# A change to a kernel

A Trainium2 kernel in raw Bass. Each change is traced through the code before it is run; then its result is given, and at the end why.

## The inputs

From the reference program:

~~~python
kernel_name = 'mk_adaln_d2_jaxref_r4_6aed17'
~~~

The reference program's inputs, by name, type and shape:

~~~text
L0_attn_x: float32 [4, 1024, 256]
L0_attn_ln_scale: float32 [256]
L0_attn_ln_bias: float32 [256]
L0_attn_W_hidden: float32 [256, 1024]
L0_attn_b_hidden: float32 [1024]
L0_attn_W_qk: float32 [256, 128]
L0_attn_b_qk: float32 [128]
L0_attn_os_weight: float32 [2, 128]
L0_attn_os_bias: float32 [2, 128]
L0_attn_W_out: float32 [512, 256]
L0_attn_b_out: float32 [256]
L0_ffn_router_w: float32 [256, 64]
L0_ffn_router_b: float32 [64]
L0_ffn_w1: float32 [64, 256, 64]
L0_ffn_b1: float32 [64, 64]
L0_ffn_w2: float32 [64, 64, 256]
L0_ffn_b2: float32 [64, 256]
L0_ffn_sw1: float32 [2, 256, 512]
L0_ffn_sb1: float32 [2, 512]
L0_ffn_sw2: float32 [2, 512, 256]
L0_ffn_sb2: float32 [2, 256]
L0_c: float32 [4, 256]
L0_wmod: float32 [256, 1536]
L1_attn_Wq: float32 [256, 256]
L1_attn_bq: float32 [256]
L1_attn_Wk: float32 [256, 256]
L1_attn_bk: float32 [256]
L1_attn_Wv: float32 [128, 256]
L1_attn_bv: float32 [128]
L1_attn_Wqv: float32 [512, 256]
L1_attn_bqv: float32 [512]
L1_attn_Ws: float32 [1, 48]
L1_attn_bs: float32 [1]
L1_attn_Wf: float32 [256, 256]
L1_attn_bf: float32 [256]
L1_attn_Wr1: float32 [512, 256]
L1_attn_br1: float32 [512]
L1_attn_Wr2: float32 [256, 512]
L1_attn_br2: float32 [256]
L1_attn_g1: float32 [256]
L1_attn_b1: float32 [256]
L1_attn_g2: float32 [256]
L1_attn_b2: float32 [256]
L1_ffn_W_r: float32 [256, 256]
L1_ffn_W_k: float32 [256, 256]
L1_ffn_W_v: float32 [256, 256]
L1_ffn_mu_r: float32 [256]
L1_ffn_mu_k: float32 [256]
L1_c: float32 [4, 256]
L1_wmod: float32 [256, 1536]
~~~

## The kernel

This version passes the check below. Parts that the changes do not touch are left out, as marked.

~~~python
from contextlib import ExitStack
import numpy as np
import concourse.bass as bass
from concourse import mybir
F32 = mybir.dt.float32
F32R = mybir.dt.float32r
BF16 = mybir.dt.bfloat16
ACT = mybir.ActivationFunctionType
ALU = mybir.AluOpType
X_AXIS = mybir.AxisListType.X
P = 128
DIM = 256
KT = DIM // P
BATCH, SEQ = 4, 1024
TILES = SEQ // P
CHUNK = 512
CT = CHUNK // P
CHUNKS = SEQ // CHUNK
TOKENS = BATCH * SEQ
EPS = 1e-5
SHIFT_A, SCALE_A, GATE_A, SHIFT_B, SCALE_B, GATE_B = range(6)
MOD = 6 * DIM
START = 1
# ... lines 24 to 27 left out
        self.engine, self.semaphore, self.n = engine, semaphore, 0
# ... lines 29 to 31 left out
    def wait(self, back=0):
# ... lines 33 to 37 left out
class Room:
    raised, retired = [], []
    def __init__(self, nc, ctx, name):
        self.nc, self.ctx, self.name, self.counters, self.raised_here = nc, ctx, name, [], []
    def sb(self, name, shape, dt=F32):
        return self.ctx.enter_context(self.nc.sbuf_tensor(f"{self.name}_{name}", list(shape), dt))
    def ps(self, name, shape, dt=F32):
        return self.ctx.enter_context(self.nc.psum_tensor(f"{self.name}_{name}", list(shape), dt))
    def sem(self, name):
        semaphore = self.ctx.enter_context(self.nc.semaphore(f"{self.name}_{name}"))
        assert semaphore.num not in Room.retired
        Room.raised.append(semaphore)
        self.raised_here.append(semaphore)
        return semaphore
    def counter(self, name):
        self.counters.append(self.sem(name))
# ... lines 54 to 61 stand in the diff
    kept_numbers = {semaphore.num for semaphore in kept}
# ... lines 63 to 71 left out
def product3(pe, out, weights, moving, first, last):
    (w_hi, w_lo), (m_hi, m_lo) = weights, moving
    pe.matmul(out, w_hi, m_hi, start=first, stop=False)
    pe.matmul(out, w_hi, m_lo, start=False, stop=False)
    return pe.matmul(out, w_lo, m_hi, start=False, stop=last)
def cut(pair, *index):
    return tuple(half[index] for half in pair)
# ... lines 79 to 81 left out
    def __init__(self, room, name, loads, weights, staging, identity=None):
# ... lines 83 to 111 left out
    def vector(self, vec, start=0, end=None):
# ... lines 113 to 123 left out
    def wait_weights(self, engine, count=None):
        engine.wait_ge(self.lo_done, count or len(self.weights))
# ... lines 126 to 135 left out
def stage_mod(nc, c_t, wmods, mod_d, mod_cols_d, x_in, ga, loading):
    LAYERS, PARTS = len(wmods), MOD // P
    with ExitStack() as ctx:
        room = Room(nc, ctx, "mod")
        c_raw, c_act = room.sb("c_raw", [P, KT, LAYERS * BATCH]), room.sb("c_act", [P, KT, LAYERS * BATCH])
        w = room.sb("w", [P, LAYERS, KT, MOD])
        cols = room.sb("cols", [P, LAYERS, PARTS, BATCH])
# ... lines 143 to 153 left out
        power_ready, var_ready, rstd_ready, x_used = (
            room.sem(n) for n in ("power_ready", "var_ready", "rstd_ready", "x_used"))
        x, rows, stats, moments, mod = ga.x_ln, ga.rows, ga.stats, ga.moments, ga.mod
        with nc.Block() as block:
# ... lines 158 to 210 left out
            def _(vec):
                step = Steps(vec, mod_step)
                def columns_of(layer):
                    vec.wait_ge(product_done, layer + 1)
                    vec.tensor_copy(cols[:, layer], cols_ps[layer][:]).then_inc(mod_step, step.one())
                    step.wait()
                    part = cols[:, layer].rearrange("p (w k) b -> p w (k b)", k=KT)
                    for which in (SCALE_A, SCALE_B):
                        vec.tensor_scalar(part[:, which], part[:, which], 1.0, None, ALU.add).then_inc(mod_step, step.one())
                    gates = [(part[:, which], sign[:, n]) for n, which in enumerate((GATE_A, GATE_B))]
                    for gate, s in gates:
                        vec.tensor_scalar(s, gate, 0.0, 2.0, ALU.is_ge, ALU.mult).then_inc(mod_step, step.one())
                    step.wait()
                    for gate, s in gates:
                        vec.scalar_tensor_tensor(gate, gate, -1.0, gate, ALU.mult, ALU.max).then_inc(mod_step, step.one())
                    step.wait()
                    for gate, s in gates:
                        vec.tensor_scalar(gate, gate, 0.25, None, ALU.max).then_inc(mod_step, step.one())
                    step.wait()
                    for n, (gate, s) in enumerate(gates):
                        vec.scalar_tensor_tensor(gate, s, -1.0, gate, ALU.add, ALU.mult).then_inc(
                            cols_ready if n else mod_step, 1 if n else step.one())
                    step.wait()
                    vec.wait_ge(cols_ready, layer + 1)
                    vec.tensor_copy(by_batch[:, layer].rearrange("p (b n) -> p n b", b=BATCH),
                                    cols[:, layer]).then_inc(by_batch_ready, 1)
                    vec.wait_ge(lines_full, layer + 1)
                    vec.tensor_copy(lines[:, layer], lines_ps[layer][:]).then_inc(lines_ready, 1)
# ... lines 239 to 244 left out
                def normalise(source, n, done):
                    vec.wait_ge(rstd_ready, n)
                    newton_rsqrt(vec, step, ga.rstd[:], ga.var[:], ga.scratch[:])
                    step.wait()
                    for t in range(TILES):
# ... lines 250 to 261 stand in the diff
                for which, op in ((SCALE_A, ALU.mult), (SHIFT_A, ALU.add)):
                    vec.tensor_tensor(rows[:], rows[:], mod[:, 0, which].unsqueeze(1).to_broadcast([P, TILES, DIM]),
                                      op).then_inc(mod_step, step.one())
                    step.wait()
# ... lines 266 to 271 stand in the diff
        self.nc, self.room = nc, Room(nc, ctx, "gw")
        sb = self.room.sb
        self.ident = sb("ident", [P, P])
        self.hidden = self.room.pair("hidden", [P, KT, w["W_hidden"].shape[1]])
        self.qk = self.room.pair("qk", [P, KT, P])
# ... lines 277 to 280 left out
        self.v_bias = sb("v_bias", [P, w["v_bias"].shape[0]])
# ... lines 282 to 298 left out
def stage_gated_attention(nc, x_in, x_out, w):
# ... lines 300 to 307 left out
    with ExitStack() as ctx:
        room = Room(nc, ctx, "ga")
        sb, sem = room.sb, room.counter
        ident, ln_col, gate_bias, qk_cols, v_bias, out_bias = (
            w.ident, w.ln_col, w.gate_bias, w.qk_cols, w.v_bias, w.out_bias)
# ... lines 313 to 317 left out
        xt = sb("xt", [P, 2, CHUNK])
        x_t = room.pair("x_t", [P, KT, SEQ])
# ... lines 320 to 334 left out
        x_ln_in, x_ln_used, x_res_in, x_stored = sem("x_ln_in"), sem("x_ln_used"), sem("x_res_in"), sem("x_stored")
        var_ready, rstd_ready, rows_ready = sem("var_ready"), sem("rstd_ready"), sem("rows_ready")
        gate_copied, marked = sem("gate_copied"), sem("marked")
        shared_full = sem("shared_full")
        xt_ready, x_t_ready = sem("xt_ready"), sem("x_t_ready")
        qk_ready, qk_split = sem("qk_ready"), sem("qk_split")
        gate_ready = sem("gate_ready")
        v_biased, v_hi_ready, v_ready = sem("v_biased"), sem("v_hi_ready"), sem("v_ready")
        score_full, relu_ready, attn_hi_ready, attn_ready = (
            sem("score_full"), sem("relu_ready"), sem("attn_hi_ready"), sem("attn_ready"))
        o_step = sem("o_step")
        og_scaled, og_hi_ready, og_ready = sem("og_scaled"), sem("og_hi_ready"), sem("og_ready")
        y_full1 = sem("y_full1")
        y_biased, y_gated, x_ready = [sem("y_biased0"), sem("y_biased1")], sem("y_gated"), sem("x_ready")
# ... lines 349 to 357 left out
        def shared_free(pe, trip, use):
# ... lines 359 to 367 left out
            elif u < V0:
                pe.wait_ge(gate_ready, at(trip, CHUNKS * HT, u - G0 + 1))
            elif u < Y0:
                pe.wait_ge(v_biased, at(trip, TILES, u - V0 + 1))
            else:
                pe.wait_ge(y_biased[0], at(trip, CT, u - Y0 + 1))
# ... lines 374 to 379 stand in the diff
                def trip_of(trip, first, last):
                    if not last:
                        sp.wait_ge(x_ln_used, at(trip, 1, 1))
                        sp.dma_start(x_ln[:], src_x[trip + 1]).then_inc(x_ln_in, 16)
                    if not first:
                        store(trip - 1, 1)
                    sp.wait_ge(x_stored, at(trip, 16 * CHUNKS, 0))
                    sp.dma_start(x_res[:], src_res[trip]).then_inc(x_res_in, 16)
                    store(trip, 0)
                trips(sp, trip_of)
                store(BATCH - 1, 1)
                sp.wait_ge(x_stored, at(BATCH, 16 * CHUNKS, 0))
            @block.gpsimd
            def _(pool):
                clear_retired(pool)
                def rsqrt(index, n):
                    pool.wait_ge(var_ready, at(index, 2, n))
                    pool.tensor_tensor(rstd[:], var[:], power[:], ALU.pow).then_inc(rstd_ready, 1)
                def gate_and_add(batch, c):
                    for t in range(CT):
                        n = c * CT + t
                        pool.wait_ge(y_biased[c], at(batch, CT, t + 1))
# ... lines 402 to 406 left out
                def trip_of(trip, first, last):
# ... lines 408 to 416 left out
                    pool.wait_ge(x_res_in, at(trip, 16, 16))
# ... lines 418 to 420 left out
                trips(pool, trip_of)
# ... lines 422 to 428 stand in the diff
                    pe.wait_ge(og_ready, at(batch, CHUNKS * HT, HT * (c + 1)))
                    for t in range(CT):
                        if c == 0:
                            shared_free(pe, trip, Y0 + t)
                        elif t >= 2:
                            pe.wait_ge(y_biased[1], at(batch, CT, t - 1))
# ... lines 435 to 443 left out
                def trip_of(trip, first, last):
# ... lines 445 to 490 left out
                    for s in range(STEPS):
# ... lines 492 to 496 left out
                        for m in range(HT):
                            if j == 0 and c > 0:
                                pe.wait_ge(og_scaled, at(trip, CHUNKS * HT, HT * (c - 1) + m + 1))
                            mm = product3(pe, o_ps[m][:], cut(v, slice(None), j, slice(m * P, (m + 1) * P)),
                                          cut(attn, slice(None), s % RING), j == 0, j == TILES - 1)
                        mm.then_inc(o_step, 1)
                        if s == TILES + 1:
                            project(trip, 0, trip)
                trips(pe, trip_of)
# ... lines 506 to 511 stand in the diff
                        act.wait_ge(shared_full, at(trip, USES, T0 + u + 1))
                        act.wait_ge(x_t_ready, at(trip, CHUNKS * KT, max(0, u - 1)))
                        for out in (xt[:, u % 2], x_t[0][:, k, c * CHUNK:(c + 1) * CHUNK]):
                            ins = act.activation(out, shared_ps[(T0 + u) % 2][:], ACT.Identity,
                                                 bias=ln_col[:, 1, k:k + 1], scale=ln_col[:, 0, k:k + 1])
                        ins.then_inc(xt_ready, 1)
                    for c in range(CHUNKS):
                        act.wait_ge(shared_full, at(trip, USES, QK0 + c + 1))
                        act.activation(qk_act[:, c], shared_ps[(QK0 + c) % 2][:], ACT.Silu,
                                       bias=qk_cols[:, 0:1]).then_inc(qk_ready, 1)
# ... lines 522 to 537 left out
                    for t in range(TILES):
                        act.wait_ge(v_biased, at(trip, TILES, t + 1))
                        for out in (v[0][:, t], v_tmp[:, t % 2]):
                            ins = act.activation(out, v_tmp[:, t % 2], ACT.Silu)
# ... lines 542 to 551 left out
                    round_og(1)
                trips(act, trip_of)
            @block.vector
            def _(vec):
                step = Steps(vec, vec_step)
                def normalise(index):
                    def statistics():
                        vec.wait_ge(x_ln_in, at(index, 16, 16))
# ... lines 560 to 570 left out
                    def modulate(t):
                        step.wait()
                        ins = vec.tensor_scalar(rows[:, t], x_ln[:, t], moments[:, t, 0:1], rstd[:, t:t + 1],
# ... lines 574 to 688 left out
        self.room = room = Room(nc, ctx, "pi")
        self.x, self.x_stored = room.sb("x", [P, CT, DIM]), room.counter("x_stored")
# ... lines 691 to 693 left out
        self.stat, self.cols = room.sb("stat", [P, TILES, 2]), room.sb("cols", [P, 4, KT])
def stage_experts(nc, x_in, x_out, h_d, stat_d, mod_d, mod_cols_d, weights_d, w, project, project_w):
# ... lines 696 to 705 left out
    with ExitStack() as ctx:
        room = Room(nc, ctx, "moe")
        sb, sem = room.sb, room.counter
        ident = sb("ident", [P, P])
# ... lines 710 to 718 left out
        SHIFT, SCALE, GATE = (n - SHIFT_B for n in (SHIFT_B, SCALE_B, GATE_B))
        columns = sb("columns", [P, 7, CT])
        var, rstd, scratch, power, row_max, row_sum, top_sum = (columns[:, n] for n in range(7))
        QUARTER, STAGED, GROUP = 1024, 3, 4
# ... lines 723 to 731 left out
        x, x_stored = project.x, project.x_stored
        rows = x
        logits, marked = (x[:, n].rearrange("p (t e) -> p t e", t=CT) for n in range(2))
# ... lines 735 to 742 left out
        xt = x[:].rearrange("p (k t) n -> p k (t n)", k=KT)
        x_t = [room.pair(f"x_t{n}", [P, KT, CHUNK]) for n in range(2)]
# ... lines 745 to 754 left out
        loading = Loading(room, "load", [(w_r[:], w["router_w"].rearrange("(k p) n -> p k n", p=P)), (b1[:], w["b1_cols"]), (shared_b2[:], w["sb2_cols"]),
                                         (router_b[:], w["router_b"].partition_broadcast(P)), (mod[:], mod_cols_d[:, 0, SHIFT_B * KT:])],
                          pieces, slots, ident[:])
# ... lines 758 to 761 left out
        var_ready, rstd_ready, rows_ready = sem("var_ready"), sem("rstd_ready"), sem("rows_ready")
        turned, xt_ready, x_t_ready = sem("turned"), sem("xt_ready"), sem("x_t_ready")
# ... lines 764 to 772 left out
        y_t_ready, y_back, x_ready = sem("y_t_ready"), sem("y_back"), sem("x_ready")
# ... lines 774 to 789 left out
        with nc.Block() as block:
# ... lines 791 to 871 left out
            def _(pool):
# ... lines 873 to 888 left out
                def project_rows():
                    pool.wait_ge(ahead_h, 32)
                    for t in range(TILES):
                        pool.tensor_scalar(project.rows[:, t], project.rows[:, t], project.stat[:, t, 1:2],
                                           project.stat[:, t, 0:1], ALU.mult, ALU.add)
                chunks(pool, first, main, project_rows)
            @block.tensor
            def _(pe):
                start_counters(pe, room)
                start_counters(pe, project.room)
                def turn(c, slot):
                    pe.wait_ge(rows_ready, at(c, 1, 1))
                    if not (isinstance(c, int) and c == 0):
                        pe.wait_ge(x_ready, at(c - 1, KT, 0))
                    for k in range(KT):
                        for t in range(CT):
                            mm = pe.transpose(misc_ps[k][:, t * P:(t + 1) * P], rows[:, t, k * P:(k + 1) * P], ident[:])
                        mm.then_inc(turned, 1)
# ... lines 907 to 976 left out
                def turn(c, slot):
                    b = c // PER_BATCH
                    for k in range(KT):
                        act.wait_ge(turned, at(c, KT, KT))
                        for out in (xt[:, k], x_t[slot][0][:, k]):
                            ins = act.activation(out, misc_ps[k][:], ACT.Identity,
                                                 bias=mod[:, SHIFT * KT + k, bass.ds(b, 1)],
                                                 scale=mod[:, SCALE * KT + k, bass.ds(b, 1)])
                        ins.then_inc(xt_ready, 1)
# ... lines 986 to 1211 left out
HEADS, HEAD_DIM = 16, 16
ROWS_V, QUERY_V = 8, 32
V_ALL = ROWS_V * HEAD_DIM
V_ONE, V_QUERY = V_ALL, V_ALL + 2
V_WIDTH = V_QUERY + HEADS
V_USED = V_ONE + 1
SPLITS = 3
class AttentionInputs:
# ... lines 1220 to 1222 left out
        self.room = Room(nc, ctx, "ai")
        sb = self.room.sb
        self.values = sb("values", [P, BATCH * TILES, V_WIDTH])
        self.q_stacks, self.k_stacks = (sb(f"{n}_stacks", [P, self.SLOTS, SEQ], BF16) for n in "qk")
        self.q_stack, self.k_stack = ([stacks[:, n] for n in range(self.SLOTS)] for stacks in (self.q_stacks, self.k_stacks))
        self.max_cols, self.ident = sb("max_cols", [P, P], BF16), sb("ident", [P, P], BF16)
# ... lines 1229 to 1231 left out
        self.parts_stored = [self.room.sem(f"parts_stored{n}") for n in range(2)]
# ... lines 1233 to 1242 left out
    def prepare(self, pool):
        step, stack = Steps(pool, self.const_step), self.TERMS * HEAD_DIM
        for buffer, value in [(self.max_cols[:], 0.0), (self.ident[:], 0.0), (self.mask[:], 0.0)] + [
                (self.k_stack[n][stack:P, :], 1.0) for n in range(self.SLOTS)]:
# ... lines 1247 to 1251 left out
        for part in range(SPLITS):
            ins = pool.affine_select(out=self.mask[:], in_=self.mask[:], compare_op=ALU.not_equal, fill=1.0,
                                     base=-(stack + part * TILES), pattern=[[-1, TILES]], channel_multiplier=1)
            if part < SPLITS - 1:
                ins.then_inc(self.const_step, step.one())
                step.wait()
        ins.then_inc(self.constants, 1)
# ... lines 1259 to 1270 stand in the diff
        sb, sem = room.sb, room.sem
        ident = sb("ident", [P, P])
        w_q, w_k = room.pair("w_q", [P, KT, DIM]), room.pair("w_k", [P, KT, DIM])
        w_v = room.pair("w_v", [P, KT, V_WIDTH])
        cols, values = project.cols, attention.values
        q_bias = sb("q_bias", [P, KT])
        v_bias = sb("v_bias", [P, V_WIDTH])
# ... lines 1278 to 1280 left out
        loading = Loading(room, "load", [
# ... lines 1282 to 1287 left out
        fold_in, fold_step, power_ready, folded = (
            room.sem("fold_in"), room.sem("fold_step"), room.sem("power_ready"), room.sem("folded"))
# ... lines 1290 to 1303 left out
        def fold(vec):
            step = Steps(vec, fold_step)
            step.n = 4
            vec.wait_ge(fold_in, 16 * 6)
            query = [(wqv[:, k], raw[:, k, V_QUERY:]) for k in range(KT)] + [(bqv[:], v_bias[:, V_QUERY:])]
            for source, out in query:
                vec.tensor_tensor(source.rearrange("p (h n) -> p h n", n=QUERY_V),
                                  source.rearrange("p (h n) -> p h n", n=QUERY_V),
                                  ws[:, 0:QUERY_V].unsqueeze(1).to_broadcast([P, HEADS, QUERY_V]),
                                  ALU.mult).then_inc(fold_step, step.one())
            step.wait()
            for source, out in query:
                vec.tensor_reduce(out, source.rearrange("p (h n) -> p h n", n=QUERY_V), X_AXIS,
                                  ALU.add).then_inc(fold_step, step.one())
            step.wait()
            for source, out in query:
                vec.tensor_scalar(out, out, float(QUERY_V) ** -0.5, None, ALU.mult).then_inc(fold_step, step.one())
            step.wait()
            vec.tensor_scalar(v_bias[:, V_QUERY:], v_bias[:, V_QUERY:], ws[:, QUERY_V + HEAD_DIM:], None,
                              ALU.add).then_inc(fold_step, step.one())
            vec.tensor_copy(w_v[0][:], raw[:]).then_inc(fold_step, step.one())
            step.wait()
            vec.tensor_tensor(w_v[1][:], raw[:], w_v[0][:].bitcast(F32), ALU.subtract).then_inc(folded, 1)
        x7, h7 = project.x, sb("h7", [P, CT, DIM])
        stats, moments = sb("stats", [P, CT, 6]), sb("moments", [P, CT, 2])
        var, rstd, scratch = sb("var", [P, CT]), sb("rstd", [P, CT]), sb("scratch", [P, CT])
        h = [sb(f"h{n}", [P, TILES, DIM]) for n in range(2)]
# ... lines 1331 to 1337 stand in the diff
        h_in, h7_stored = [sem(f"h_in{n}") for n in range(2)], sem("h7_stored")
        var_ready, rstd_ready, h7_ready, stat7_ready = sem("var_ready"), sem("rstd_ready"), sem("h7_ready"), sem("stat7_ready")
        rows_ready, full = sem("rows_ready"), sem("full")
        xt_ready, x_t_ready = sem("xt_ready"), sem("x_t_ready")
        part_ready, parts_ready = sem("part_ready"), sem("parts_ready")
        parts_stored, parts_d = attention.parts_stored, attention.parts_d
        values_ready = sem("values_ready")
# ... lines 1345 to 1347 left out
        rows_at = lambda b: rows[b % 2] if b else project.rows
        def past(engine, semaphore, count):
            if count > 0:
                engine.wait_ge(semaphore, count)
        def bank(kind, b, n):
            return banks[number[kind, b, n] % BANKS]
        def wait_full(engine, kind, b, n):
            engine.wait_ge(full, number[kind, b, n] + 1)
        with nc.Block() as block:
            @block.sync
            def _(sp):
# ... lines 1359 to 1366 left out
                loading.small(sp)
                load_h(2)
                for b in range(BATCH):
                    if b == 1:
                        load_h(3)
                        sp.wait_ge(parts_stored[0], 16 * 2 * KT)
                        start_counters(sp, attention.room)
                        attention.load(sp, 0, 0, 0)
                        attention.load(sp, 1, 0, 1)
                    for n in range(2 * KT):
                        which, m = divmod(n, KT)
# ... lines 1378 to 1384 stand in the diff
                sp.wait_ge(project.x_stored, at(TOKENS // CHUNK, 16, 0))
            @block.gpsimd
            def _(pool):
                pool.memset(power[:], -0.5).then_inc(power_ready, 1)
                loading.gpsimd(pool)
# ... lines 1390 to 1412 left out
            def _(pe):
                def free(kind, b, n):
                    old = number[kind, b, n] - BANKS
                    if old < 0:
                        return
                    kind, b, n = uses[old]
                    if kind == "T":
                        pe.wait_ge(xt_ready, b * T_USES + n + 1)
                    elif kind == "Q":
# ... lines 1422 to 1487 stand in the diff
                def statistics(source, n):
# ... lines 1489 to 1499 left out
                def last_statistics():
                    statistics(x7, 1)
                def last_normal():
                    deviation(1)
                    for t in range(CT):
                        vec.tensor_scalar(h7[:, t], x7[:, t], moments[:, t, 0:1], rstd[:, t:t + 1],
                                          ALU.subtract, ALU.mult).then_inc(vec_step, step.one())
                def last_modulate(which, op):
                    step.wait()
                    loading.wait_small(vec)
                    ins = vec.tensor_tensor(h7[:], h7[:], mod[:, which].unsqueeze(1).to_broadcast([P, CT, DIM]), op)
                    if which == SHIFT_A:
                        ins.then_inc(h7_ready, 1)
                    else:
                        ins.then_inc(vec_step, step.one())
                def last_statistics_h():
                    vec.wait_ge(h7_ready, 1)
                    statistics(h7, 2)
                def last_finish():
                    deviation(2)
                    vec.scalar_tensor_tensor(moments[:, :, 0], moments[:, :, 0], -1.0, rstd[:],
# ... lines 1521 to 1533 stand in the diff
                    out = [parts[b % 2][:, which, m, s, c * CHUNK:(c + 1) * CHUNK] for s in range(SPLITS)]
                    vec.wait_ge(part_ready, b * QK_USES + n + 1)
                    vec.tensor_tensor(tmp, tmp, out[0], ALU.subtract).then_inc(vec_step, step.one())
                    step.wait()
                    vec.tensor_copy(out[1], tmp).then_inc(vec_step, step.one())
                    step.wait()
# ... lines 1540 to 1566 stand in the diff
    STACK = TERMS * HEAD_DIM
    SHIFT = SPLITS * TILES
    FULL = STACK + SHIFT
    HALVES = SEQ // 512
    GROUP = 3
    GROUPS = -(-TILES // GROUP)
# ... lines 1573 to 1575 left out
    with ExitStack() as ctx:
        room = Room(nc, ctx, "at")
        sb, sem = room.sb, room.counter
        values, q_stack, k_stack = inputs.values, inputs.q_stack, inputs.k_stack
        half_max, q_max = sb("half_max", [P, TILES, HALVES]), sb("q_max", [P, TILES])
        max_cols, ident, mask = inputs.max_cols, inputs.ident, inputs.mask
# ... lines 1582 to 1592 left out
        score_row_in, dots_ready = room.sem("score_row_in"), sem("dots_ready")
        q_in, k_in = inputs.q_in, inputs.k_in
        max_full = [sem(f"max_full{n}") for n in range(HALVES)]
        max_read, max_split, max_turned, shift_ready = (
            sem("max_read"), sem("max_split"), sem("max_turned"), sem("shift_ready"))
        score_full, prob_ready = sem("score_full"), sem("prob_ready")
        out_full, mixed_ready = sem("out_full"), sem("mixed_ready")
        weight_shifted, weight_exp, weight_ready = sem("weight_shifted"), sem("weight_exp"), sem("weight_ready")
        composed, pool_step, vec_step = sem("composed"), room.sem("pool_step"), room.sem("vec_step")
# ... lines 1602 to 1632 left out
            return (head, tile) if head else None
# ... lines 1634 to 1639 stand in the diff
                             ).then_inc(score_row_in, 16)
# ... lines 1641 to 1650 left out
                        ahead.wait_small(sp)
# ... lines 1652 to 1657 stand in the diff
                pool.wait_ge(score_row_in, 16)
                def step_of(u, number):
# ... lines 1660 to 1691 left out
                    pool.tensor_tensor(attended[:, bass.ds(b * TILES, TILES), bass.ds(h * HEAD_DIM, HEAD_DIM)],
                                       product[:, :, 0], product[:, :, 1], ALU.add).then_inc(composed, 1)
                    sums.restart()
# ... lines 1695 to 1701 stand in the diff
                    def max_tile(head, t):
# ... lines 1703 to 1744 left out
                    for t in range(TILES):
# ... lines 1746 to 1751 left out
                        if maxima and t == SPREAD_SLOT:
                            pe.wait_ge(max_split, maxima.at(1, 1))
                            pe.transpose(turned_ps, max_cols[:], ident[:]).then_inc(max_turned, 1)
# ... lines 1755 to 1757 left out
                            max_tile(*work)
# ... lines 1759 to 1764 stand in the diff
                        inputs.wait_stored(act)
                    if number == AHEAD_STEP + 2:
                        ahead.wait_weights(act)
                    def copy_group(g):
# ... lines 1769 to 1773 left out
                        bank = out_ps[(head.offset * GROUPS + g) % 2]
# ... lines 1775 to 1777 left out
                    for t in range(TILES):
# ... lines 1779 to 1783 left out
                        if composing and t == COMPOSE_SLOT + 1:
                            act.wait_ge(weight_shifted, composing.at(1, 1))
                            act.activation(weight[:], weight[:], ACT.Exp).then_inc(weight_exp, 1)
# ... lines 1787 to 1789 left out
                        ahead.scalar(act)
                steps(act, step_of)
            @block.vector
            def _(vec):
                step = Steps(vec, vec_step)
                vec.wait_ge(inputs.constants, 1)
                def step_of(u, number):
                    maxima, _, _, composing, following = stages(u, number)
                    def read_max(head, t):
                        for half in range(HALVES):
                            vec.wait_ge(max_full[half], head.at(TILES, t + 1))
                            vec.tensor_reduce(half_max[:, t, half:half + 1], max_ps[half][:], X_AXIS,
                                              ALU.max).then_inc(max_read, 1)
                    def split_max():
                        vec.wait_ge(max_read, maxima.at(TILES * HALVES, TILES * HALVES))
                        vec.tensor_reduce(q_max[:], half_max[:], X_AXIS, ALU.max, negate=True).then_inc(vec_step, step.one())
                        for part in range(SPLITS):
                            step.wait()
                            place = max_cols[:, STACK + part * TILES:STACK + (part + 1) * TILES]
                            ins = vec.tensor_copy(place, q_max[:])
# ... lines 1810 to 1881 left out
        self.room = Room(nc, ctx, "tw")
        sb, pair = self.room.sb, self.room.pair
        hidden = w["Wr1T"].shape[1]
        self.ident = sb("ident", [P, P])
# ... lines 1886 to 1888 left out
        self.cols = sb("cols", [P, 4 * KT])
        self.bias = sb("bias", [2, 2 * DIM + hidden])
# ... lines 1891 to 1905 left out
        step = Steps(vec, self.bias_step)
# ... lines 1907 to 1928 left out
    X_SLOTS = 4
    DEPTH = 3
    uses = []
    for it in range(ALL + DEPTH):
        for kind, back, first, end in (("A", 0, 0, KT), ("C", 1, 0, KT), ("R", 3, 0, PAIRS), ("K", 3, 0, KT),
                                       ("B", 0, 0, PAIRS), ("D", 1, 0, HT // 2), ("G", 2, 0, KT),
                                       ("D", 1, HT // 2, HT), ("V", 3, 0, PAIRS), ("E", 1, 0, PAIRS)):
# ... lines 1936 to 1984 left out
        def bank(kind, c, n):
            return banks[number[kind, c, n] % BANKS]
        def by_tile(kind, c, n):
            return bank(kind, c, n)[:].rearrange("p (t n) -> p t n", n=DIM)
        def wait_full(engine, kind, c, n):
            engine.wait_ge(full, number[kind, c, n] + 1)
# ... lines 1991 to 2084 left out
                def free(kind, c, n):
                    u = number[kind, c, n] - BANKS
                    if u >= 0:
                        old, oc, i = uses[u]
                        pe.wait_ge(bank_read[old], PER[old] * oc + i + 1)
                def turn(kind, c, k, source):
                    free(kind, c, k)
                    for t in range(CT):
                        mm = pe.transpose(bank(kind, c, k)[:, t * P:(t + 1) * P],
                                          source[:, t, k * P:(k + 1) * P], ident[:])
                    mm.then_inc(full, 1)
# ... lines 2096 to 2204 left out
                def turned(c):
                    b, first = c // CHUNKS, 1 + in_batch(c)
                    act.wait_ge(mixed_ready, max(0, 2 * KT * (c - 1)))
                    for k in range(KT):
                        wait_full(act, "G", c, k)
                        act.activation(h_t[:, k, first:first + CHUNK], bank("G", c, k)[:], ACT.Identity,
                                       bias=mod_cols[:, SHIFT_B * KT + k, b:b + 1],
                                       scale=mod_cols[:, SCALE_B * KT + k, b:b + 1]).then_inc(h_t_ready, 1)
# ... lines 2213 to 2467 left out
~~~

## The check

Each version is built for the chip and then run in the instruction-level simulator with its race detector on. The run must end, and the outputs must be finite and agree with the reference within bounds. A version can fail by a data race, a semaphore race, a deadlock, NaN or inf, wrong values, a read of memory that it has not written, or a refusal by the build. The simulator fills memory that was never written with NaN and refuses most reads of bytes that still belong to an earlier tile.

## Change 1, to the kernel above

~~~diff
--- before.py
+++ after.py
@@ -54,8 +54,8 @@
         return self.counters[-1]
     def pair(self, name, shape):
         return self.sb(name + "_hi", shape, F32R), self.sb(name + "_lo", shape, F32R)
-def start_counters(engine, room):
-    for counter in room.counters:
+def start_counters(engine, room, share=0, shares=1):
+    for counter in room.counters[share::shares]:
         engine.sem_inc(counter, START)
 def retire_semaphores(*kept_rooms):
     kept = [semaphore for room in kept_rooms for semaphore in room.raised_here]
@@ -250,12 +250,11 @@
                         ins = vec.tensor_scalar(rows[:, t], source[:, t], moments[:, t, 0:1], ga.rstd[:, t:t + 1],
                                                 ALU.subtract, ALU.mult)
                     ins.then_inc(done, 1)
-                columns_of(0)
                 vec.wait_ge(x_in_sem, 16)
                 for t in range(TILES):
                     vec.bn_stats(stats[:, t], x[:, t]).then_inc(mod_step, step.one())
                 variance()
-                columns_of(1)
+                columns_of(0)
                 normalise(x, 1, x_used)
                 vec.wait_ge(x_used, 1)
                 vec.wait_ge(first_mod_in, 16)
@@ -266,6 +265,7 @@
                 for t in range(TILES):
                     vec.bn_stats(stats[:, t], rows[:, t]).then_inc(mod_step, step.one())
                 variance()
+                columns_of(1)
                 normalise(rows, 2, x_used)
 class GatedAttentionWeights:
     def __init__(self, nc, ctx, w):
@@ -374,6 +374,7 @@
         with nc.Block() as block:
             @block.sync
             def _(sp):
+                start_counters(sp, room, 0, 3)
                 def store(batch, c):
                     sp.wait_ge(x_ready, at(batch, TILES, CT * (c + 1)))
                     sp.dma_start(dst_x[batch, :, c], x_res[:, c]).then_inc(x_stored, 16)
@@ -422,7 +423,7 @@
                 gate_and_add(BATCH - 1, 1)
             @block.tensor
             def _(pe):
-                start_counters(pe, room)
+                start_counters(pe, room, 2, 3)
                 for counter, signalled in ((x_ln_in, 16), (x_ln_used, 1), (var_ready, 2), (rstd_ready, 2), (rows_ready, 1)):
                     pe.sem_inc(counter, signalled)
                 def project(batch, c, trip):
@@ -506,6 +507,7 @@
                 project(BATCH - 1, 1, None)
             @block.scalar
             def _(act):
+                start_counters(act, room, 1, 3)
                 def trip_of(trip, first, last):
                     for u in range(CHUNKS * KT):
                         c, k = divmod(u, KT)
@@ -1259,12 +1261,16 @@
 def stage_project(nc, h_d, stat_d, mod_d, w, project, attention):
     T_USES, QK_USES, BANKS, TMPS = CHUNKS * KT, 2 * KT * CHUNKS, 8, 4
     LAST = BATCH - 1
+    T_AT, X_SLOTS = 3, 3
     uses = [("T", 0, u) for u in range(T_USES)]
     for b in range(BATCH):
-        uses += [("Q", b, n) for n in range(QK_USES)]
-        if b < LAST:
-            uses += [("T", b + 1, u) for u in range(T_USES)]
-        uses += [("V", b, t) for t in range(TILES)]
+        for n in range(QK_USES):
+            uses.append(("Q", b, n))
+            if b:
+                uses.append(("V", b - 1, n))
+            if b < LAST and 0 <= n - T_AT < T_USES:
+                uses.append(("T", b + 1, n - T_AT))
+    uses += [("V", LAST, t) for t in range(TILES)]
     number = {use: n for n, use in enumerate(uses)}
     with ExitStack() as ctx:
         room = Room(nc, ctx, "pj")
@@ -1331,7 +1337,7 @@
         stat = [sb(f"stat{n}", [P, TILES, 2]) for n in range(2)]
         rows = [sb(f"rows{n}", [P, TILES, DIM]) for n in range(2)]
         xt = sb("xt", [P, 2, CHUNK])
-        x_t = [room.pair(f"x_t{n}", [P, KT, SEQ]) for n in range(2)]
+        x_t = [room.pair(f"x_t{n}", [P, KT, SEQ]) for n in range(X_SLOTS)]
         qk_tmp = sb("qk_tmp", [P, TMPS, CHUNK])
         parts = [sb(f"parts{n}", [P, 2, KT, SPLITS, SEQ], BF16) for n in range(2)]
         banks = [room.ps(f"bank{n}", [P, 512]) for n in range(BANKS)]
@@ -1378,7 +1384,7 @@
                         sp.wait_ge(parts_ready, b * QK_USES + CHUNKS * (n + 1))
                         sp.dma_start(parts_d[which, b, :, m * P:(m + 1) * P, :].rearrange("s p n -> p s n"),
                                      parts[b % 2][:, which, m]).then_inc(parts_stored[b % 2], 16)
-                    if b == 0:
+                    if b == 1:
                         sp.wait_ge(h7_ready, 1)
                         sp.dma_start(rows_of(h_d)[LAST, :, CT:TILES], h7[:]).then_inc(h7_stored, 16)
                 sp.wait_ge(h7_stored, 16)
@@ -1422,66 +1428,66 @@
                         pe.wait_ge(part_ready, b * QK_USES + n + 1)
                     else:
                         pe.wait_ge(values_ready, b * TILES + n + 1)
-                def turn(b):
-                    for u in range(T_USES):
-                        c, k = divmod(u, KT)
-                        free("T", b, u)
-                        past(pe, rows_ready, (b - 1) * TILES + CT * (c + 1))
-                        for t in range(CT):
-                            mm = pe.transpose(bank("T", b, u)[:, t * P:(t + 1) * P],
-                                              rows_at(b)[:, c * CT + t, k * P:(k + 1) * P], ident[:])
-                        mm.then_inc(full, 1)
+                def turn(b, u):
+                    c, k = divmod(u, KT)
+                    past(pe, rows_ready, (b - 1) * TILES + CT * (c + 1))
+                    for t in range(CT):
+                        mm = pe.transpose(bank("T", b, u)[:, t * P:(t + 1) * P],
+                                          rows_at(b)[:, c * CT + t, k * P:(k + 1) * P], ident[:])
+                    mm.then_inc(full, 1)
+                def query_or_key(b, n):
+                    which, m, c = n // (KT * CHUNKS), n // CHUNKS % KT, n % CHUNKS
+                    pe.wait_ge(x_t_ready, b * T_USES + KT * (c + 1))
+                    for k in range(KT):
+                        mm = product3(pe, bank("Q", b, n)[:],
+                                      cut((w_q, w_k)[which], slice(None), k, slice(m * P, (m + 1) * P)),
+                                      cut(x_t[b % X_SLOTS], slice(None), k, slice(c * CHUNK, (c + 1) * CHUNK)),
+                                      k == 0, k == KT - 1)
+                    mm.then_inc(full, 1)
+                def value(b, t):
+                    if b == 0 and t == 0:
+                        pe.wait_ge(folded, 1)
+                    for k in range(KT):
+                        mm = product3(pe, bank("V", b, t)[:, 0:V_WIDTH],
+                                      cut(x_t[b % X_SLOTS], slice(None), k, slice(t * P, (t + 1) * P)),
+                                      cut(w_v, slice(None), k), k == 0, k == KT - 1)
+                    mm.then_inc(full, 1)
                 loading.wait_identity(pe)
-                turn(0)
-                loading.wait_weights(pe)
-                for b in range(BATCH):
-                    for n in range(QK_USES):
-                        which, m, c = n // (KT * CHUNKS), n // CHUNKS % KT, n % CHUNKS
-                        free("Q", b, n)
-                        pe.wait_ge(x_t_ready, b * T_USES + KT * (c + 1))
-                        for k in range(KT):
-                            mm = product3(pe, bank("Q", b, n)[:],
-                                          cut((w_q, w_k)[which], slice(None), k, slice(m * P, (m + 1) * P)),
-                                          cut(x_t[b % 2], slice(None), k, slice(c * CHUNK, (c + 1) * CHUNK)),
-                                          k == 0, k == KT - 1)
-                        mm.then_inc(full, 1)
-                    if b < LAST:
-                        turn(b + 1)
-                    pe.wait_ge(folded, 1)
-                    for t in range(TILES):
-                        free("V", b, t)
-                        for k in range(KT):
-                            mm = product3(pe, bank("V", b, t)[:, 0:V_WIDTH],
-                                          cut(x_t[b % 2], slice(None), k, slice(t * P, (t + 1) * P)),
-                                          cut(w_v, slice(None), k), k == 0, k == KT - 1)
-                        mm.then_inc(full, 1)
+                for n, (kind, b, step) in enumerate(uses):
+                    if n == T_USES:
+                        loading.wait_weights(pe)
+                    free(kind, b, step)
+                    {"T": turn, "Q": query_or_key, "V": value}[kind](b, step)
             @block.scalar
             def _(act):
                 loading.scalar(act)
-                def turned(b):
-                    for u in range(T_USES):
-                        c, k = divmod(u, KT)
-                        wait_full(act, "T", b, u)
-                        past(act, x_t_ready, b * T_USES + u - 1)
-                        for out in (xt[:, u % 2], x_t[b % 2][0][:, k, c * CHUNK:(c + 1) * CHUNK]):
-                            ins = act.activation(out, bank("T", b, u)[:], ACT.Identity,
-                                                 bias=cols[:, 1, k:k + 1], scale=cols[:, 0, k:k + 1])
-                        ins.then_inc(xt_ready, 1)
-                turned(0)
+                def turned(b, u):
+                    c, k = divmod(u, KT)
+                    wait_full(act, "T", b, u)
+                    past(act, x_t_ready, b * T_USES + u - 1)
+                    for out in (xt[:, u % 2], x_t[b % X_SLOTS][0][:, k, c * CHUNK:(c + 1) * CHUNK]):
+                        ins = act.activation(out, bank("T", b, u)[:], ACT.Identity,
+                                             bias=cols[:, 1, k:k + 1], scale=cols[:, 0, k:k + 1])
+                    ins.then_inc(xt_ready, 1)
+                def biased(b, n):
+                    which, m, c = n // (KT * CHUNKS), n // CHUNKS % KT, n % CHUNKS
+                    if n == 0:
+                        past(act, parts_stored[b % 2], 16 * 2 * KT * (b // 2))
+                    wait_full(act, "Q", b, n)
+                    past(act, parts_ready, b * QK_USES + n - TMPS + 1)
+                    bias = cols[:, 3, m:m + 1] if which else q_bias[:, m:m + 1]
+                    for out in (qk_tmp[:, n % TMPS], parts[b % 2][:, which, m, 0, c * CHUNK:(c + 1) * CHUNK]):
+                        ins = act.activation(out, bank("Q", b, n)[:], ACT.Identity, bias=bias,
+                                             scale=1.0 if which else float(HEAD_DIM) ** -0.5)
+                    ins.then_inc(part_ready, 1)
+                for u in range(T_USES):
+                    turned(0, u)
                 act.wait_ge(fold_step, 4)
                 for b in range(BATCH):
-                    past(act, parts_stored[b % 2], 16 * 2 * KT * (b // 2))
                     for n in range(QK_USES):
-                        which, m, c = n // (KT * CHUNKS), n // CHUNKS % KT, n % CHUNKS
-                        wait_full(act, "Q", b, n)
-                        past(act, parts_ready, b * QK_USES + n - TMPS + 1)
-                        bias = cols[:, 3, m:m + 1] if which else q_bias[:, m:m + 1]
-                        for out in (qk_tmp[:, n % TMPS], parts[b % 2][:, which, m, 0, c * CHUNK:(c + 1) * CHUNK]):
-                            ins = act.activation(out, bank("Q", b, n)[:], ACT.Identity, bias=bias,
-                                                 scale=1.0 if which else float(HEAD_DIM) ** -0.5)
-                        ins.then_inc(part_ready, 1)
-                    if b < LAST:
-                        turned(b + 1)
+                        biased(b, n)
+                        if b < LAST and 0 <= n - T_AT < T_USES:
+                            turned(b + 1, n - T_AT)
             @block.vector
             def _(vec):
                 step = Steps(vec, vec_step)
@@ -1521,13 +1527,16 @@
                                              ALU.mult, ALU.mult).then_inc(vec_step, step.one())
                     step.wait()
                     vec.tensor_copy(moments[:, :, 1], rstd[:]).then_inc(stat7_ready, 1)
-                def turned(b):
-                    for u in range(T_USES):
-                        c, k = divmod(u, KT)
-                        part = (slice(None), k, slice(c * CHUNK, (c + 1) * CHUNK))
-                        vec.wait_ge(xt_ready, b * T_USES + u + 1)
-                        vec.tensor_tensor(x_t[b % 2][1][part], xt[:, u % 2], x_t[b % 2][0][part].bitcast(F32),
-                                          ALU.subtract).then_inc(x_t_ready, 1)
+                def turned(b, u):
+                    c, k = divmod(u, KT)
+                    part = (slice(None), k, slice(c * CHUNK, (c + 1) * CHUNK))
+                    vec.wait_ge(xt_ready, b * T_USES + u + 1)
+                    vec.tensor_tensor(x_t[b % X_SLOTS][1][part], xt[:, u % 2], x_t[b % X_SLOTS][0][part].bitcast(F32),
+                                      ALU.subtract).then_inc(x_t_ready, 1)
+                def value(b, t):
+                    wait_full(vec, "V", b, t)
+                    vec.tensor_tensor(values[:, b * TILES + t], bank("V", b, t)[:, 0:V_WIDTH], v_bias[:],
+                                      ALU.add).then_inc(values_ready, 1)
                 def split(b, n):
                     which, m, c = n // (KT * CHUNKS), n // CHUNKS % KT, n % CHUNKS
                     tmp = qk_tmp[:, n % TMPS]
@@ -1540,27 +1549,22 @@
                     vec.tensor_tensor(out[2], tmp, out[1], ALU.subtract).then_inc(parts_ready, 1)
                 query_scale(vec)
                 loading.vector(vec)
-                turned(0)
+                for u in range(T_USES):
+                    turned(0, u)
+                between = {(0, 1): last_statistics, (0, 4): last_normal, (0, 6): lambda: fold(vec),
+                           (1, 1): lambda: last_modulate(SCALE_A, ALU.mult), (1, 3): lambda: last_modulate(SHIFT_A, ALU.add),
+                           (1, 5): last_statistics_h, (2, 0): last_finish}
                 for b in range(BATCH):
                     for n in range(QK_USES):
                         split(b, n)
-                        if b == 0 and n == 1:
-                            last_statistics()
-                    if b == 0:
-                        fold(vec)
-                    if b < LAST:
-                        turned(b + 1)
-                    if b == 0:
-                        last_normal()
-                        last_modulate(SCALE_A, ALU.mult)
-                        last_modulate(SHIFT_A, ALU.add)
-                        last_statistics_h()
-                    if b == 1:
-                        last_finish()
-                    for t in range(TILES):
-                        wait_full(vec, "V", b, t)
-                        vec.tensor_tensor(values[:, b * TILES + t], bank("V", b, t)[:, 0:V_WIDTH], v_bias[:],
-                                          ALU.add).then_inc(values_ready, 1)
+                        if b:
+                            value(b - 1, n)
+                        if b < LAST and 0 <= n - T_AT < T_USES:
+                            turned(b + 1, n - T_AT)
+                        if (b, n) in between:
+                            between[b, n]()
+                for t in range(TILES):
+                    value(LAST, t)
 def stage_attention(nc, inputs, attended, tail, ws_in):
     ALL = BATCH * HEADS
     TERMS, SLOTS = inputs.TERMS, inputs.SLOTS
@@ -1634,6 +1638,7 @@
         with nc.Block() as block:
             @block.sync
             def _(sp):
+                start_counters(sp, room, 0, 3)
                 def load(head):
                     inputs.load(sp, head.slot, head.number // HEADS, head.number % HEADS)
                 sp.dma_start(score_row[:], ws_in[0, QUERY_V:QUERY_V + HEAD_DIM].partition_broadcast(P)
@@ -1652,6 +1657,7 @@
                 steps(sp, step_of)
             @block.gpsimd
             def _(pool):
+                start_counters(pool, room, 1, 3)
                 ahead.gpsimd(pool)
                 clear_retired(pool)
                 sums = Steps(pool, pool_step)
@@ -1695,7 +1701,6 @@
                 steps(pool, step_of)
             @block.tensor
             def _(pe):
-                start_counters(pe, room)
                 pe.wait_ge(inputs.constants, 1)
                 def step_of(u, number):
                     maxima, scoring, mixing, _, following = stages(u, number)
@@ -1759,6 +1764,7 @@
                 steps(pe, step_of)
             @block.scalar
             def _(act):
+                start_counters(act, room, 2, 3)
                 def step_of(u, number):
                     _, scoring, mixing, composing, _ = stages(u, number)
                     if number == 1:
~~~

### Trace

1. Hunks in order.
 - `start_counters`: slice `[share::shares]`.
 - `stage_mod`: `columns_of(0)` goes after the first `variance()`, `columns_of(1)` after the second.
 - Gated attention: START raised by sp (0,3), act (1,3), pe (2,3).
 - `stage_project`: new `uses` order; `x_t` has 3 slots; h7 stored after b=1.
 - PE, ACT and vector bodies of that stage: split per use and interleaved; the `between` table.
 - `stage_attention`: START by sp, pool and act instead of pe.

2. Is every counter raised exactly once? Slices 0::3, 1::3 and 2::3 partition the list. Gated attention has shares 0, 1, 2 on sp, act, pe; attention has them on sp, pool, act, with the pe call deleted. The experts stage and `start_counters(sp, attention.room)` use the defaults, which give the full list.

3. Does a START from another engine confuse a wait? Previously pe raised START before its own signals. Now `shared_full`, raised by pe, may get START from sp or act. At trip 0, u=0, act waits for START+1 = 2 (taking T0 as 0). Values {START, p1} meet it; if START were late, {p1, p2} would. In either case p1 has happened, because matmuls complete in program order, so the data guarded is complete. For a strict ambiguity test the question remains whether pe can signal twice before START.

4. Narrowing that question. In the printed declarations `x_ln_in` is 0, `rows_ready` 6, `shared_full` 9 and `y_biased0` 27, provided lines 320-334 declare no counter. On that count sp raises 6, 9 and 27. PE itself adds only 1 to `rows_ready`, so a wait for START+1 there needs sp's START; whether pe takes such a wait on trip 0, and what `shared_free` waits for then, stands in left-out lines. In attention, each half of `max_ps` has one buffer and vector signals `max_read` after each read. If `max_tile` (left out) waits for that, pe cannot signal the second max on one half before vector passed START+1. A residual risk remains, though no guarded access becomes unsafe.

5. The explicit `pe.sem_inc(x_ln_in, 16)` stays. sp issues the next x_ln DMA only after `x_ln_used` reaches 2, which needs both START (another engine) and pe's 1. Vector then waits for 33 = 1+16+16, all of them. This one is closed by `sp.wait_ge(x_ln_used, at(trip, 1, 1))`.

6. `stage_mod`: can the move deadlock? `first_mod_in` is now awaited before `columns_of(1)`. Layer 0's lines are signalled earlier by `lines_ready`. If sp sent layer 1 before the first-mod load, it would hang; lines 158 to 210 are left out. The printed reads use only `mod[:, 0, which]`, which layer 0 supplies, so the move needs nothing from layer 1. `columns_of` uses cols, sign, by_batch and lines, not var or moments, so pool's rstd work is undisturbed.

7. `uses` by hand, T_USES=4, QK_USES=8. Numbers 0-3 are T(0). b=0 gives Q0 Q1 Q2 Q3 T(1,0) Q4 T(1,1) Q5 T(1,2) Q6 T(1,3) Q7. b=1 gives Q0 V(0,0) Q1 V(0,1) and so on, with T(2,0) after Q3,V(0,3). After b=3 come V(3,0..7). ACT runs biased(n), turned(n-3); vector runs split, value, turned. Each consumer meets its own uses in PE order.

8. Banks: use n takes bank n%8, after `free` awaits the consumer of use n-8 by kind. For instance number 8 is T(1,0); its predecessor is T(0,0), so pe waits for `xt_ready` 1. V(0,0) is number 17, predecessor 9 = Q(0,4), `part_ready` 5. Each count matches the cumulative increment, and both ACT reads precede it in issue order on a strict FIFO. Bank overlap between engines is closed by `free(kind, b, step)`.

9. `x_t` slots. During batch b, V reads b-1, Q reads b, T fills b+1: three distinct slots. T(3) refills slot 0, last read by V(0,7) in b=1. ACT waits `full` through T(3,0), whose number exceeds V(0,7), and the Trainium skill (TensorE page) states that matmuls complete in program order. The lo half follows through `xt_ready`. `xt` slot u%2 needs `x_t_ready >= 4b+u-1`: at b=1,u=0 it is 3, so use 2 was read.

10. ACT temporary: biased(0,4) waits `parts_ready` 1, freeing `qk_tmp[0]`; biased(1,0) waits 5. `parts[0]` for b=2 waits 64 = 4 DMAs of 16, all of batch 0. That wait moved into n==0 and was kept.

11. Vector between-work. last_statistics at (0,1) precedes last_normal at (0,4). fold at (0,6) precedes V(0,0)'s product, and pe waits `folded` there only, enough for later ones on that queue. last_modulate at (1,1) begins with `step.wait()`, covering h7 from last_normal. The SHIFT trip at (1,3) waits for the SCALE trip the same way. last_statistics_h waits `h7_ready`. last_finish at (2,0) precedes T(3,2), which needs the last rows after Q(2,5).

12. Can pool form a cycle? rows(2) is the first write of `rows[0]`, since batch 0 uses `project.rows`; rows(3) reuses `rows[1]` after T(1), finished in b=0. The second rstd needs statistics from (1,5), whose predecessors need only batches 1 and 2. Pool's order is left out, but no printed dependency closes a loop.

13. The h7 store now follows `load_h(3)`. If that load covered rows CT:TILES, it would read unstored DRAM. `h7_stored` is awaited only at the end, and stat7 statistics are made in SBUF for h7, which points to the load covering the other half; its body is left out. Before storing, sp waits `h7_ready`, reached at (1,3), so no hang.

14. Space: one more pair adds 2*2*1024*4 = 16 KiB per partition. Printed tiles (parts 48, x_t 48, h and rows 32, values 18.3 KiB, and others) are large; the total cannot be formed. PSUM is unchanged at 8 banks.

15. Weighing. No certain fault follows from printed lines. The riskiest new access is ACT's refill of `x_t` slot 0, closed by `wait_full(act, "T", b, u)`. Residual risks are START ordering, SBUF room, and hidden sp/pool order. The forecast is a pass.

Verdict before the run: it passes the check (chance of passing: 73 in 100).

### Result

The version failed with a semaphore race.

~~~text
SemaphoreRace: Activation (I-14565) waits for semaphore $126 at_score_full >= 2, which can be met by Pool (I-12126) (incremented it to 1), PE (I-12552) (incremented it to 2) and also by PE (I-12552) (incremented it to 2), PE (I-12559) (incremented it to 3): on hardware the wait may pass after either.
~~~

## Trying a fix

Step 3 left open whether PE can signal twice before START; step 4 only weighed `max_full`. The message answers for `score_full`: Activation's wait for 2 is met by Pool's START and one PE signal (I-12552), or by two PE signals (I-12552, I-12559) with START still missing. Once `start_counters(pe, room)` became `start_counters(pool, room, 1, 3)`, nothing orders Pool's START before PE's signals. A repair must place every START before PE's first signal. As each engine raises its share in list order, the last counter of each share vouches for all of it, and the last three counters belong to three different shares. PE waiting for START on those keeps the sharing. Gated attention, where sp and act raise shares, gets the same wait.

~~~diff
--- before.py
+++ after.py
@@ -58,4 +58,7 @@
     for counter in room.counters[share::shares]:
         engine.sem_inc(counter, START)
+def wait_counters(engine, room, shares):
+    for counter in room.counters[-shares:]:
+        engine.wait_ge(counter, START)
 def retire_semaphores(*kept_rooms):
     kept = [semaphore for room in kept_rooms for semaphore in room.raised_here]
@@ -425,4 +428,5 @@
             def _(pe):
                 start_counters(pe, room, 2, 3)
+                wait_counters(pe, room, 3)
                 for counter, signalled in ((x_ln_in, 16), (x_ln_used, 1), (var_ready, 2), (rstd_ready, 2), (rows_ready, 1)):
                     pe.sem_inc(counter, signalled)
@@ -1702,4 +1706,5 @@
             @block.tensor
             def _(pe):
+                wait_counters(pe, room, 3)
                 pe.wait_ge(inputs.constants, 1)
                 def step_of(u, number):
~~~

After the three waits, every PE signal follows every START, so `score_full` can reach 2 only with START counted. Each sharing engine raises START as its first act, so the waits cannot deadlock. The awaited counters, likely `weight_exp`, `weight_ready`, `composed` and `y_biased1`, `y_gated`, `x_ready`, are signalled only after PE's work, hence after the wait. A counter declared in left-out lines, or a fault that this race hid in later stages, remains the risk; a pass is expected. Chance of passing: 82 in 100.

The patched version passed the check.

The run confirms that the added waits remove the race; the patched version was not run on a chip. The patch cures the fault and keeps the sharing, but holds PE's first work until all shares are raised. In gated attention one of the waits is on PE's own share and adds no order, and no run showed a race there. "Only weighed `max_full`" is false: step 4 also counted gated-attention counters. "A repair must place every START before PE's first signal" asks more than the rule: for the reported wait it is enough that the START of `score_full` precedes PE's signals on `score_full`, and raising that START on PE would do it too. That nothing but PE's work leads to the awaited counters' signals rests on left-out lines.

## Why change 1 failed

The deciding rule comes from the check: different increments must not be able to meet one wait. An increment that the wait did not count is safe when it is ordered after the wait or after the increments that the wait counted. Before the change, `start_counters(pe, room)` gave that order through PE's own queue.

At this wait only the checker objects, provided that ACT's left-out read behind it needs no more than PE's first signal: the Trainium skill (TensorE page) has matmuls complete in program order, so a late START only delays ACT. Not run on a chip.

The trace in hindsight. Step 3 found the mechanism: "if START were late, {p1, p2} would." Step 4 let it go. It indexed some gated-attention counters but not attention's `score_full`, and for attention argued only about `max_ps`, then wrote "A residual risk remains, though no guarded access becomes unsafe." Safe data was set against the strict ambiguity test that step 3 had itself named, although such a wait is a listed failure by itself. Step 15 kept "START ordering" as residual and forecast a pass.

Provided that lines 1582 to 1592 declare no counter, the printed declarations give `score_full` index 7 and 7 % 3 = 1, hence Pool. Even a `max_split` wait would not have settled it: Pool raises index 4 before index 7, so START on the former does not prove START on the latter. The patched version waits on the last counter of each share, which does prove it.

The recount of step 4's gated-attention indices (0, 6, 9, 27) holds. The `shared_full` doubt of step 3 is closed in the patched version by the wait placed after `start_counters(pe, room, 2, 3)`.

To carry over. When the initial increments of counters are spread over engines, index every counter to its share and check that its START comes from the engine that signals it or is ordered before those signals, or else that every increment which a wait does not count is ordered after that wait or after the increments that the wait counted; safe data does not close an ambiguous wait under this check.
